# A change to a kernel

A Trainium2 kernel in raw Bass. Each change is traced through the code before it is run; then its result is given, and at the end why.

## The inputs

The reference program's inputs, by name, type and shape:

~~~text
x: float32 [32, 128, 128]
ctx_512: float32 [32, 128, 64]
g_xattn: float32 [1]
g_ffn: float32 [1]
L0_xattn_Wq: float32 [128, 1024]
L0_xattn_Wk: float32 [64, 1024]
L0_xattn_Wv: float32 [64, 1024]
L0_xattn_Wo: float32 [1024, 128]
L0_xattn_bo: float32 [128]
L0_ffn_gate_w: float32 [32, 128]
L0_ffn_gate_bias: float32 [32]
L0_ffn_expert_gate: float32 [32, 64, 128]
L0_ffn_expert_up: float32 [32, 64, 128]
L0_ffn_expert_down: float32 [32, 128, 64]
L0_ffn_shared_gate: float32 [128, 128]
L0_ffn_shared_up: float32 [128, 128]
L0_ffn_shared_down: float32 [128, 128]
~~~

## The kernel

This version passes the check below. Parts that the changes do not touch are left out, as marked.

~~~python
from contextlib import ExitStack
import concourse.bass as bass
from concourse import mybir
F32 = mybir.dt.float32
F32R = mybir.dt.float32r
BF16 = mybir.dt.bfloat16
I32 = mybir.dt.int32
ACT = mybir.ActivationFunctionType
ALU = mybir.AluOpType
AX_X = mybir.AxisListType.X
P = 128
NB = 32
D = 128
HEADS, HD, CD = 16, 64, 64
PAIRS = HEADS // 2
CB = 4
NCH = NB // CB
CT = CB * P
NE, EI = 32, 64
GROUPS, GE = 4, 8
GROUPS_TAKEN = 2
UNITS = NE // 2 + 1
# ... lines 23 to 25 left out
SCALE = float(HD) ** -0.5
ROUTED_SCALING = 2.5
EPS = 1e-5
LOWEST, PICKED = -1.0e30, 3.0e38
# ... lines 30 to 41 stand in the diff
ROUTE_LEVELS = 13
def build(nc, x, ctx_nat, ctx_t, g_xattn, g_ffn, wq_t, wk_t, wv_t, wo, bo, router_t, router_bias, experts, out):
    with ExitStack() as stack:
        def sb(name, shape, dt=F32):
            return stack.enter_context(nc.sbuf_tensor(name, shape, dt))
        def sem(name):
            return stack.enter_context(nc.semaphore(name))
        def raw(ap):
            return ap.bitcast(F32)
        def flat(ap, n):
# ... lines 52 to 58 stand in the diff
        tanh_g = sb("tanh_g", [P, 2])
        bo_bc = sb("bo_bc", [P, D])
# ... lines 61 to 63 left out
            area[:, i, :].rearrange("p (h n) -> p h n", h=PAIRS) for i in range(4))
        probs_t = area[:, 0:2, :].rearrange("p a n -> p (a n)").rearrange("p (k h n) -> p k h n", k=4, h=4)
# ... lines 66 to 73 stand in the diff
        ctx_keys = sb("ctx_keys", [P, CB, CD + 1])
        ctx_raw = sb("ctx_raw", [P, CB, P])
# ... lines 76 to 98 left out
        w_raw = sb("w_raw", [P, 2, WSTEP])
        w_hi = sb("w_hi", [P, WCOLS], F32R)
# ... lines 101 to 117 stand in the diff
        group_pick = sb("group_pick", [P, CB, 8])
        group_left = sb("group_left", [P, CB, GROUPS + 6])
        group_mask = sb("group_mask", [P, CB, GROUPS])
        masked = sb("masked", [P, CB, NE])
        expert_top = sb("expert_top", [P, CB, 8])
        expert_left = sb("expert_left", [P, CB, NE])
# ... lines 124 to 135 stand in the diff
        raw_in = [sem(f"raw_in{b}") for b in range(CB)]
        wraw_in = [sem("wraw_in0"), sem("wraw_in1")]
        maxrow_in = [sem("maxrow_in0"), sem("maxrow_in1")]
        result_free = sem("result_free")
        zeroed, const_step, const_ready = sem("zeroed"), sem("const_step"), sem("const_ready")
        neg_zeroed, neg_ready = sem("neg_zeroed"), sem("neg_ready")
        tanh_ready, bo_ready = sem("tanh_ready"), sem("bo_ready")
        fold_done, ahi_ready, alo_ready, c_ready = (
            sem("fold_done"), sem("ahi_ready"), sem("alo_ready"), sem("c_ready"))
        ln_step, xn_ready = [sem("ln_step"), sem("ln2_step")], sem("xn_ready")
        xt_done, xhi_ready, xlo_ready = sem("xt_done"), sem("xhi_ready"), sem("xlo_ready")
        g_done, ghi_ready, glo_ready = sem("g_done"), sem("ghi_ready"), sem("glo_ready")
        ctxhi_ready, ctx_ready = sem("ctxhi_ready"), sem("ctx_ready")
        warm_ready = sem("warm_ready")
        waits_passed, loads_begun = sem("waits_passed"), sem("loads_begun")
        wsplit_hi, wsplit_ready = sem("wsplit_hi"), sem("wsplit_ready")
        smax_done, max_ready = sem("smax_done"), sem("max_ready")
        maxt_done, maxt_ready = sem("maxt_done"), sem("maxt_ready")
        st_done, exp_ready = sem("st_done"), sem("exp_ready")
        u_done, inv_ready, norm_ready = sem("u_done"), sem("inv_ready"), sem("norm_ready")
# ... lines 156 to 165 stand in the diff
        y_done, result_ready = sem("y_done"), sem("result_ready")
        def wait(eng, s, value):
            if isinstance(value, int) and value <= 0:
                return
            eng.wait_ge(s, value)
# ... lines 171 to 176 left out
        def in_chunks(eng, body):
            body(0, True, False)
            with eng.Fori(1, NCH - 1) as c:
                body(c, False, False)
            body(NCH - 1, False, True)
        def in_chunk_pairs(eng, body):
            body(0, 0, True, False)
            with eng.Fori(0, NCH // 2 - 1) as i:
                body(2 * i + 1, 1, False, False)
                body(2 * i + 2, 0, False, False)
            body(NCH - 1, (NCH - 1) % 2, False, True)
        def free_of(slots, c, u):
            if u >= slots:
                return UNITS * c + u - slots + 1
            before = max(v for v in range(UNITS) if v % slots == u)
            return UNITS * c - UNITS + before + 1
        block = stack.enter_context(nc.Block())
        @block.sync
        def _(sp):
            def wait_first(s, value):
                wait(sp, s, value)
                sp.sem_inc(loads_begun, 1)
# ... lines 199 to 242 left out
            def attention(c, first, last):
                for b in range(CB):
# ... lines 245 to 252 left out
                        load_max_row(t + 1, (b + 1) % 2, t - 1)
                    if not (last and b > 0):
# ... lines 255 to 265 stand in the diff
            nc.gpsimd.memset(wk_diag, 0.0).then_inc(zeroed, 1)
# ... lines 267 to 282 stand in the diff
                wait(pool, st_done, 4 * (t - CB) + 4)
                nc.gpsimd.tensor_tensor(ctx_hi[:, b, :], ctx_raw[:, b, :], ones_col[:].broadcast_to([P, P]), ALU.mult)\
# ... lines 285 to 288 left out
            def split_weights(slot, t, nth, contexts):
                cols = bass.ds(t * WSTEP, WSTEP)
                pool.wait_ge(wraw_in[slot], 16 * nth + 16)
                pool.wait_ge(ctx_ready, contexts)
                nc.gpsimd.tensor_tensor(w_hi[:, cols], w_raw[:, slot, :], ones_col[:].broadcast_to([P, WSTEP]),
                                        ALU.mult).then_inc(wsplit_hi, 1)
# ... lines 295 to 297 left out
            def add_bias(t, c):
                pool.wait_ge(xn_ready, CB * (c + 1))
                tile = x_sb[:, bass.ds(t, 1), :].rearrange("p a d -> p (a d)")
                nc.gpsimd.tensor_tensor(tile, tile, bo_gated[:], ALU.add).then_inc(bias_added, 1)
# ... lines 302 to 313 stand in the diff
                    split_weights(b % 2, t, 2 * c + b // 2, NB if last else t + CB)
                    add_bias(t, c)
                    if not last:
                        split_context(b, t + CB, c + 1)
# ... lines 318 to 333 stand in the diff
                act.wait_ge(xt_done, i + 1)
                wait(act, g_done, 8 * i)
                nc.scalar.activation(xnt_hi[:], ut_ps[:], ACT.Copy).then_inc(xhi_ready, 1)
            def g_high(g, ring):
                for j in range(4):
                    act.wait_ge(g_done, 4 * g + j + 1)
                    wait(act, st_done, 8 * g - 8)
# ... lines 341 to 343 left out
            def max_out(t, parity, loads_before):
                act.wait_ge(maxt_done, t + 1)
                wait(act, maxrow_in[parity], 32 * loads_before)
                nc.scalar.activation(max_t[:, parity, :], small_ps[0:HEADS, 0:P], ACT.Copy).then_inc(maxt_ready, 1)
            def ut_out(t, parity, r):
                act.wait_ge(ut_done, 2 * t + r + 1)
                wait(act, attn_done, t - 1)
                nc.scalar.activation(u_t[:, parity, 4 * r:4 * r + 4, :],
# ... lines 352 to 370 stand in the diff
            nc.scalar.activation(bo_gated[:], bo_bc[:], ACT.Copy, scale=tanh_g[:, 0:1]).then_inc(bo_ready, 1)
            for i in range(2):
                act.wait_ge(fold_done, i + 1)
                half = slice(4 * i, 4 * i + 4)
                nc.scalar.activation(a_hi[:, half, :], scores_ps[i][:].rearrange("p (h n) -> p h n", h=4), ACT.Copy,
                                     scale=SCALE).then_inc(ahi_ready, 1)
            xt_high(0)
            g_high(0, 0)
            for i in range(2):
                act.wait_ge(fold_done, i + 3)
                nc.scalar.activation(c_pair[:, 4 * i:4 * i + 4, :], u_ps[i][:].rearrange("p (h n) -> p h n", h=4),
                                     ACT.Copy, scale=tanh_g[:, 0:1]).then_inc(c_ready, 1)
# ... lines 383 to 390 left out
            def attention(c, first, last):
                for b in range(CB):
# ... lines 393 to 399 left out
                    if b == 1:
                        if last:
                            x2t_out(0, ut_ps)
                        else:
# ... lines 404 to 426 stand in the diff
                nc.scalar.activation(hid_hi[:, u % SLOTS, :], hid[:, u % HIDS, :], ACT.Copy).then_inc(hidhi_ready, 1)
            def y_out(c):
                act.wait_ge(down_done, UNITS * (c + 1))
                nc.scalar.activation(y_t, y_ps[:], ACT.Copy).then_inc(yt_ready, 1)
            def experts_of(c, parity, first, last):
                for u in range(UNITS):
                    act.wait_ge(gate_done, UNITS * c + u + 1)
                    wait(act, gated_ready, free_of(2, c, u))
                    nc.scalar.activation(silu_g[:, u % 2, :], gate_ps[u % 2][:], ACT.Silu).then_inc(silu_ready, 1)
                    if u >= 2:
# ... lines 437 to 455 stand in the diff
            y_out(NCH - 1)
        @block.vector
        def _(dve):
            def wait_first(s, value):
                dve.wait_ge(s, value)
                dve.sem_inc(waits_passed, 1)
            def ln_level(which, n, t, level):
                base, stepped = LN_STEPS * n, ln_step[which]
# ... lines 464 to 489 left out
                else:
# ... lines 491 to 495 left out
                    if newton_op == 0:
                        ins = nc.vector.tensor_tensor(square, r, r, ALU.mult)
# ... lines 498 to 509 left out
            def ln2_apply(n, t):
                dve.wait_ge(ln_step[1], LN_STEPS * (n + 1))
                wait(dve, xt_done, NCH + n)
                for b in range(CB):
                    nc.vector.tensor_scalar(xn[:, b, :], x_sb[:, bass.ds(t + b, 1), :].rearrange("p a d -> p (a d)"),
                                            mean2[:, bass.ds(t + b, 1)], rstd2[:, bass.ds(t + b, 1)],
                                            ALU.subtract, ALU.mult).then_inc(xn_ready, 1)
# ... lines 517 to 526 left out
            def take_max(t, parity, h, q):
                dve.wait_ge(smax_done, 4 * t + 2 * h + q + 1)
                wait(dve, maxt_done, t - 1)
                first = q * PAIRS + 4 * h
# ... lines 531 to 544 left out
            def residual(t):
# ... lines 546 to 548 left out
                nc.vector.tensor_tensor(tile, small_ps[:, D:2 * D], tile, ALU.add).then_inc(x2_ready, 1)
            def step(ins):
                ins.then_inc(route_step, 1)
                counted[0] += 1
# ... lines 553 to 566 stand in the diff
                step(nc.vector.tensor_tensor(low, silu_low[:], low_inv, ALU.mult))
            def sigmoid_rise(c):
                so_far(c)
# ... lines 570 to 588 stand in the diff
                                             top_in_group[:, :, :, 1], ALU.add))
            def best_groups(c):
                so_far(c, alone=True)
# ... lines 592 to 600 left out
            def mask_groups(c):
                so_far(c)
                step(nc.vector.tensor_scalar(group_mask[:], group_left[:, :, 0:GROUPS], PICKED, None, ALU.is_equal))
            def mask_experts(c):
# ... lines 605 to 611 stand in the diff
                for i in range(CB):
                    step(nc.vector.max(expert_top[:, i, :], masked[:, i, :]))
            def mark_experts(c):
                so_far(c, alone=True)
                for i in range(CB):
                    step(nc.vector.match_replace(expert_left[:, i, :], expert_top[:, i, :], masked[:, i, :], PICKED))
# ... lines 618 to 624 stand in the diff
            def picked_guard(c):
                so_far(c)
                step(nc.vector.tensor_scalar(weight_sum[:, 1, :], weight_sum[:, 0, :], 1e-20, None, ALU.add))
            def picked_inverse(c):
                so_far(c)
# ... lines 630 to 664 stand in the diff
            for q in range(2):
                nc.vector.memset(raw(neg_ones[q * HD:q * HD + 1, :]), -1.0).then_inc(neg_ready, 1)
# ... lines 667 to 670 left out
            for i in range(2):
                dve.wait_ge(ahi_ready, i + 1)
                half = slice(4 * i, 4 * i + 4)
                nc.vector.scalar_tensor_tensor(a_lo[:, half, :], scores_ps[i][:].rearrange("p (h n) -> p h n", h=4), SCALE,
                                               raw(a_hi[:, half, :]), ALU.mult, ALU.subtract).then_inc(alo_ready, 1)
            xt_low(0)
            for b in range(2):
                g_low(b, b)
                for h in range(2):
# ... lines 680 to 686 stand in the diff
                    for h in range(2):
                        step_of_chunk = 2 * b + h
# ... lines 689 to 698 left out
                        if not first:
                            for level in LN2_AT.get(step_of_chunk, ()):
                                ln_level(1, c - 1, t - b - CB, level)
# ... lines 702 to 709 stand in the diff
                        for q in range(2):
                            if h == 1:
                                normalise(t, b % 2, 0, q)
                            elif not (first and b == 0):
                                normalise(t - 1, (b - 1) % 2, 1, q)
# ... lines 715 to 721 stand in the diff
            for q in range(2):
                normalise(NB - 1, (NB - 1) % 2, 1, q)
            residual(NB - 2)
            residual(NB - 1)
            def levels_at(c, parity, u, place, first, last):
                if first and place == 1 and 1 <= u <= LN_LEVELS:
# ... lines 728 to 741 stand in the diff
                dve.wait_ge(y_done, c + 1)
                dve.wait_ge(result_free, 16 * c + 16)
                nc.vector.scalar_tensor_tensor(
                    result, misc_ps[:], tanh_g[:, 1:2],
                    x_sb[:, bass.ds(CB * c, CB), :].rearrange("p b d -> p (b d)"), ALU.mult, ALU.add)\
                    .then_inc(result_ready, 1)
            def gate_up(c, u):
# ... lines 749 to 774 stand in the diff
            in_chunk_pairs(dve, experts_of)
            weigh_hidden(NCH - 1, UNITS - 1)
            result_of(NCH - 1)
        @block.tensor
        def _(pe):
            def split_product(ps, w, x, start=True, stop=True):
                (wh, wl), (xh, xl) = w, x
                nc.tensor.matmul(ps, wh, xh, start=start, stop=False)
                nc.tensor.matmul(ps, wl, xh, start=False, stop=False)
                return nc.tensor.matmul(ps, wh, xl, start=False, stop=stop)
            def transpose_norm(n, ps):
                pe.wait_ge(xn_ready, CB * n + CB)
                for i in range(CB):
                    ins = nc.tensor.transpose(ps[:, i * P:(i + 1) * P], xn[:, i, :], ident[:])
                ins.then_inc(xt_done, 1)
            def g_project(ring, chunk, bank_free):
                pe.wait_ge(xlo_ready, chunk + 1)
                for j in range(4):
# ... lines 793 to 796 left out
                    for i in range(2):
                        p = 2 * j + i
                        cols = slice(ring * 2 * P, (ring + 1) * 2 * P)
                        ins = split_product(bank[j][:, i * 2 * P:(i + 1) * 2 * P],
                                            (a_hi[:, p, :], a_lo[:, p, :]), (xnt_hi[:, cols], xnt_lo[:, cols]))
                    ins.then_inc(g_done, 1)
            def max_scores(t, b, nth, h):
# ... lines 804 to 809 left out
                for i in range(4):
                    for q in range(2):
                        ins = nc.tensor.matmul(scores_ps[q][:, i * P:(i + 1) * P],
# ... lines 813 to 839 left out
            def weigh(t, b, h, q, loads):
# ... lines 841 to 845 left out
                for i in range(4):
                    ins = nc.tensor.matmul(u_ps[q][:, i * (CD + 1):(i + 1) * (CD + 1)],
                                           probs_t[:, k, i, :], ctx_keys[:, b, :], start=True, stop=True)
                ins.then_inc(u_done, 1)
            def transpose_u(t, parity, r):
                pe.wait_ge(norm_ready, 4 * t + 2 * r + 2)
                wait(pe, ut_ready, 2 * t + r)
                for i in range(4):
                    ins = nc.tensor.transpose(ut_ps[:, i * P:(i + 1) * P],
                                              u_norm[:, parity, 4 * r + i, :, :].rearrange("p q d -> p (q d)"), ident[:])
                ins.then_inc(ut_done, 1)
            def route(c, ps):
                pe.wait_ge(x2t_ready, c + 1)
                for i in range(CB):
# ... lines 860 to 865 stand in the diff
                ps = small_ps[:, D:2 * D]
                for p in range(PAIRS):
                    ins = nc.tensor.matmul(ps, u_t[:, parity, p, :], c_pair[:, p, :], start=p == 0, stop=p == PAIRS - 1)
                ins.then_inc(attn_done, 1)
            def fold(left, right, banks):
                for i in range(2):
                    for j in range(4):
                        p = 4 * i + j
                        ins = nc.tensor.matmul(banks[i][:, j * P:(j + 1) * P], left[:, p, :], right[:, p, :],
                                               start=True, stop=True)
                    ins.then_inc(fold_done, 1)
            def keep_busy(products):
                for _ in range(products):
                    nc.tensor.matmul(small_ps[:], c_pair[:, 0, :], c_pair[:, 0:4, :], start=True, stop=True)
            pe.wait_ge(warm_ready, 1)
# ... lines 881 to 887 stand in the diff
            pe.wait_ge(wvo_in, 16 * 3)
# ... lines 889 to 899 left out
            def attention(c, first, last):
                for b in range(CB):
# ... lines 902 to 913 left out
                    if b == 1:
# ... lines 915 to 922 stand in the diff
                        project_out(t - 2, b % 2, t + 1 if last and b == CB - 1 else t + 2)
# ... lines 924 to 926 left out
                    if started:
                        if b == 1:
                            if last:
# ... lines 930 to 937 stand in the diff
                        g_project(b // 2, c + 1, ((max_ready, 4 * (t + 2) + 3), (exp_ready, 4 * t + 3)))
                    weigh(t, b, 0, 1, c + 1)
            pe.wait_ge(neg_ready, 2)
            in_chunks(pe, attention)
# ... lines 942 to 947 stand in the diff
            pe.wait_ge(x2_ready, NB - 1)
            project_out(NB - 1, (NB - 1) % 2, NB)
            def weight_halves(kind, u):
# ... lines 951 to 967 stand in the diff
                if u == 0:
                    wait(pe, yt_ready, c)
                split_product(y_ps[:], weight_halves(2, u), (hid_hi[:, u % SLOTS, :], hid_lo[:, u % SLOTS, :]),
                              start=u == 0, stop=u == UNITS - 1).then_inc(down_done, 1)
            def transpose_y(c):
                pe.wait_ge(yt_ready, c + 1)
                for i in range(CB):
                    ins = nc.tensor.transpose(misc_ps[:, i * P:(i + 1) * P], y_t[:, i * P:(i + 1) * P], ident[:])
# ... lines 976 to 1015 stand in the diff
            transpose_y(NCH - 1)
def kernel(x, ctx_512, g_xattn, g_ffn, L0_xattn_Wq, L0_xattn_Wk, L0_xattn_Wv, L0_xattn_Wo, L0_xattn_bo,
# ... lines 1018 to 1039 left out
    ins = [nc.dram_tensor(n, a.shape, F32, kind="ExternalInput").ap() for n, a in arrays.items()]
# ... lines 1041 to 1044 left out
~~~

## The check

Each version is built for the chip and then run in the instruction-level simulator with its race detector on. The run must end, and the outputs must be finite and agree with the reference within bounds. A version can fail by a data race, a semaphore race, a deadlock, NaN or inf, wrong values, a read of memory that it has not written, or a refusal by the build. The simulator fills memory that was never written with NaN and refuses most reads of bytes that still belong to an earlier tile. The race detector takes semaphore waits and drains, with what follows from them, as order. Queue order serves between TensorE's matmuls and transposes, except in the row-tile case below; on another engine it does not order a compute instruction's write after an earlier compute instruction's read, whatever the distance. It also counts as data races, when nothing orders them, two engines on one PSUM bank and 32-partition quadrant, reads included; two matmuls from different row tiles of one tiling mode into one bank and quadrant; and two Pool instructions in which different Q7 cores both read or both write the same 16 partitions, the cores being counted from each operand's start partition. A wait on an engine's compute instruction covers its earlier compute instructions. Most reads of SBUF or PSUM bytes last written under another tensor's name are refused, padding included.

## Change 1, to the kernel above

~~~diff
--- before.py
+++ after.py
@@ -30,12 +30,16 @@
 GUESS_SCALE = 1.36 * 2.0 ** -66
 NEWTON_STEPS = 3
 LN_STEPS = 2 * CB + 5 + 3 * NEWTON_STEPS
-ROUTE_STEPS = 53
+ROUTE_STEPS = 48
 WARM_UP, GAP_1, GAP_2 = 5, 2, 1
 LAG = 4
 SLOTS = 6
-ROUTE_FROM = 7
-HIDS = 3
+ROUTE_FROM, ROUTE_TO = 4, 14
+HIDS = 5
+UPS = 3
+WBC_SLOTS = 4
+WBC_GROUPS = (UNITS - 1) // 2
+WEIGHTS_AT = 14
 LN_LEVELS = 5 + 3 * NEWTON_STEPS
 LN_AT = {0: range(0, 9), 1: range(9, 12), 2: range(12, LN_LEVELS)}
 LN2_AT = {4: range(0, 6), 5: range(6, 9), 6: range(9, LN_LEVELS)}
@@ -52,7 +56,6 @@
             return ap.rearrange({3: "p a b -> p (a b)", 4: "p a b c -> p (a b c)"}[n])
         x_sb = sb("x_sb", [P, NB, D])
         ident = sb("ident", [P, P])
-        ident_bf = sb("ident_bf", [P, P], BF16)
         neg_ones = sb("neg_ones", [P, P], F32R)
         ones_col = sb("ones_col", [P, 1])
         gates = sb("gates", [P, 2])
@@ -66,8 +69,8 @@
         u_norm = area[:, 2:4, :].rearrange("p a (h q d) -> p a h q d", h=PAIRS, q=2)
         u_t = area[:, 4:6, :].rearrange("p a (h n) -> p a h n", h=PAIRS)
         tokens = area.rearrange("p a n -> p (a n)").rearrange("p (a n) -> p a n", n=CT)
-        silu_g, gated, hid = tokens[:, 0:2, :], tokens[:, 2:2 + HIDS, :], tokens[:, 2 + HIDS:2 + 2 * HIDS, :]
-        result, y_t = tokens[:, 2 + 2 * HIDS, :], tokens[:, 3 + 2 * HIDS, :]
+        silu_g, hid = tokens[:, 0:2, :], tokens[:, 2:2 + HIDS, :]
+        result, y_t = tokens[:, 2 + HIDS, :], tokens[:, 3 + HIDS, :]
         a_hi = sb("a_hi", [P, PAIRS, P], F32R)
         a_lo = sb("a_lo", [P, PAIRS, P], F32R)
         c_pair = sb("c_pair", [P, PAIRS, D])
@@ -101,17 +104,12 @@
         w_lo = sb("w_lo", [P, WCOLS], F32R)
         router_w = sb("router_w", [P, NE])
         bias_bc = sb("bias_bc", [P, NE])
-        expand = sb("expand", [3 * NE, NE // 2, P], BF16)
         x2t = sb("x2t", [P, CT])
         x2t_hi = sb("x2t_hi", [P, 2, CT], F32R)
         x2t_lo = sb("x2t_lo", [P, 2, CT], F32R)
-        logits = sb("logits", [P, CB * NE])
-        logits_low = sb("logits_low", [P, CB * NE])
         tanh_half = sb("tanh_half", [P, CB * NE])
         silu_low = sb("silu_low", [P, CB * NE])
         sig = sb("sig", [P, 5, CB * NE])
-        score = sb("score", [P, CB, NE])
-        choice = sb("choice", [P, CB, NE])
         top_in_group = sb("top_in_group", [P, CB, GROUPS, 8])
         group_score = sb("group_score", [P, CB, GROUPS + 6])
         group_top = sb("group_top", [P, CB, 8])
@@ -124,12 +122,12 @@
         weight = sb("weight", [P, 2, CB, NE])
         weight_sum = sb("weight_sum", [P, 2, CB])
         weight_inv = sb("weight_inv", [P, CB])
-        rest = sb("rest", [P, 2, CB, NE])
-        w_parts = sb("w_parts", [P, CB, 3, NE], BF16)
-        w_parts_t = sb("w_parts_t", [3 * NE, 2, CT], BF16)
+        weight_rows = sb("weight_rows", [NE, CT])
+        wbc = sb("wbc", [P, WBC_SLOTS, 2, CT])
+        rows_dram = nc.dram_tensor("rows_dram", (NCH, NE, CT), F32, kind="Internal").ap()
         bank = [stack.enter_context(nc.psum_tensor(f"bank{i}", [P, 512], F32)) for i in range(8)]
         scores_ps, st_ps, u_ps, ut_ps, small_ps = bank[0:2], bank[2:4], bank[4:6], bank[6], bank[7]
-        gate_ps, up_ps, wbc_ps, y_ps, misc_ps = bank[0:2], bank[2:4], bank[4:6], bank[6], bank[7]
+        gate_ps, up_ps, route_ps, y_ps, misc_ps = bank[0:2], bank[2:5], bank[5], bank[6], bank[7]
         x_in = [sem("x_in0"), sem("x_in1")]
         wqk_in, wvo_in, small_in = sem("wqk_in"), sem("wvo_in"), sem("small_in")
         keys_in = [sem(f"keys_in{b}") for b in range(CB)]
@@ -156,10 +154,11 @@
         ut_done, ut_ready = sem("ut_done"), sem("ut_ready")
         bias_added, attn_done, x2_ready = sem("bias_added"), sem("attn_done"), sem("x2_ready")
         x2t_ready, x2hi_ready, x2lo_ready = sem("x2t_ready"), sem("x2hi_ready"), sem("x2lo_ready")
-        logits_done, logits_ready, sig_ready = sem("logits_done"), sem("logits_ready"), sem("sig_ready")
-        route_step, parts_ready = sem("route_step"), sem("parts_ready")
-        wt_done, wt_ready = sem("wt_done"), sem("wt_ready")
-        gate_done, up_done, wbc_done = sem("gate_done"), sem("up_done"), sem("wbc_done")
+        logits_done, sig_ready = sem("logits_done"), sem("sig_ready")
+        route_step, weight_ready = sem("route_step"), sem("weight_ready")
+        wt_done, wt_ready, rows_out = sem("wt_done"), sem("wt_ready"), sem("rows_out")
+        wbc_in = [sem(f"wbc_in{slot}") for slot in range(WBC_SLOTS)]
+        gate_done, up_done = sem("gate_done"), sem("up_done")
         silu_ready, gated_ready = sem("silu_ready"), sem("gated_ready")
         hid_ready, hidhi_ready, hidlo_ready = sem("hid_ready"), sem("hidhi_ready"), sem("hidlo_ready")
         down_done, yt_ready = sem("down_done"), sem("yt_ready")
@@ -255,11 +254,40 @@
                         wait_first(u_done, 4 * t)
                         load_keys((b - 1) % CB, t - 1 + CB)
             in_chunks(sp, attention)
-            sp.sem_inc(result_free, 16)
-            with sp.Fori(0, NCH) as c:
+            def store_rows(c):
+                wait_first(wt_ready, c + 1)
+                sp.dma_start(rows_dram[bass.ds(c, 1), :, :].rearrange("a e n -> (a e) n"), weight_rows[:])\
+                    .then_inc(rows_out, 16)
+            def load_group(c, g):
+                if g == 0:
+                    wait_first(rows_out, 16 * c + 16)
+                if g >= WBC_SLOTS:
+                    wait_first(hid_ready, UNITS * c + 2 * (g - WBC_SLOTS) + 3)
+                elif not isinstance(c, int) or c > 0:
+                    wait_first(hid_ready, UNITS * (c - 1) + 2 * (g + WBC_GROUPS - WBC_SLOTS) + 3)
+                for i in range(2):
+                    picked = rows_dram[bass.ds(c, 1), 4 * g + i:4 * g + i + 3:2, :].broadcast_to([EI, 2, CT])
+                    sp.dma_start(wbc[i * EI:(i + 1) * EI, g % WBC_SLOTS, :, :], picked)\
+                        .then_inc(wbc_in[g % WBC_SLOTS], 16)
+            def store_result(c):
                 wait_first(result_ready, c + 1)
                 sp.dma_start(out_dram[:, bass.ds(c * CB, CB), :], result.rearrange("p (b d) -> p b d", b=CB))\
                     .then_inc(result_free, 16)
+            def experts_of(c, first, last):
+                for g in range(WBC_SLOTS, WBC_GROUPS):
+                    if g == WBC_GROUPS - 1 and not first:
+                        store_result(c - 1)
+                    load_group(c, g)
+                if not last:
+                    store_rows(c + 1)
+                    for g in range(WBC_SLOTS):
+                        load_group(c + 1, g)
+            sp.sem_inc(result_free, 16)
+            store_rows(0)
+            for g in range(WBC_SLOTS):
+                load_group(0, g)
+            in_chunks(sp, experts_of)
+            store_result(NCH - 1)
             sp.wait_ge(result_free, 16 * NCH + 16)
         @block.gpsimd
         def _(pool):
@@ -267,16 +295,13 @@
             nc.gpsimd.memset(wv_diag, 0.0).then_inc(zeroed, 1)
             nc.gpsimd.memset(ones_col[:], 1.0).then_inc(const_step, 1)
             nc.gpsimd.memset(ident[:], 0.0).then_inc(const_step, 1)
-            nc.gpsimd.memset(ident_bf[:], 0.0).then_inc(const_step, 1)
-            nc.gpsimd.memset(expand[:], 0.0).then_inc(const_step, 1)
             nc.gpsimd.memset(raw(max_rows[:]), 0.0).then_inc(const_ready, 1)
             nc.gpsimd.memset(ctx_keys[:, :, CD:CD + 1], 1.0).then_inc(const_ready, 1)
             nc.gpsimd.memset(group_score[:], LOWEST).then_inc(const_ready, 1)
             nc.gpsimd.memset(group_pick[:], LOWEST).then_inc(const_ready, 1)
-            pool.wait_ge(const_step, 4)
-            for m in (ident, ident_bf):
-                nc.gpsimd.affine_select(out=m[:], in_=m[:], compare_op=ALU.not_equal, fill=1.0, base=0,
-                                        pattern=[[-1, P]], channel_multiplier=1).then_inc(const_ready, 1)
+            pool.wait_ge(const_step, 2)
+            nc.gpsimd.affine_select(out=ident[:], in_=ident[:], compare_op=ALU.not_equal, fill=1.0, base=0,
+                                    pattern=[[-1, P]], channel_multiplier=1).then_inc(const_ready, 1)
             def split_context(b, t, c):
                 pool.wait_ge(raw_in[b], 32 * c + 32)
                 wait(pool, bias_added, t - CB + 1)
@@ -302,12 +327,7 @@
             for b in range(CB):
                 split_context(b, b, 0)
             pool.wait_ge(ctx_ready, CB)
-            for part in range(3):
-                picks = expand[part * NE:(part + 1) * NE].rearrange("j u (e i) -> j u e i", e=2)
-                nc.gpsimd.affine_select(out=picks, in_=picks, compare_op=ALU.not_equal, fill=1.0, base=0,
-                                        pattern=[[-2, NE // 2], [-1, 2], [0, EI]], channel_multiplier=1)\
-                    .then_inc(const_ready, 1)
-            pool.wait_ge(const_ready, 9)
+            pool.wait_ge(const_ready, 5)
             def attention(c, first, last):
                 for b in range(CB):
                     t = CB * c + b
@@ -318,16 +338,21 @@
             pool.wait_ge(bo_ready, 1)
             pool.wait_ge(x_in[1], 16)
             in_chunks(pool, attention)
-            def experts_low(c):
+            def x2t_low(c, parity):
+                pool.wait_ge(x2hi_ready, c + 1)
+                nc.gpsimd.tensor_tensor(x2t_lo[:, parity, :], x2t[:], raw(x2t_hi[:, parity, :]), ALU.subtract)\
+                    .then_inc(x2lo_ready, 1)
+            def experts_low(c, parity, first, last):
                 for u in range(UNITS):
                     n = UNITS * c + u
                     pool.wait_ge(hidhi_ready, n + 1)
                     wait(pool, down_done, free_of(SLOTS, c, u))
                     nc.gpsimd.tensor_tensor(hid_lo[:, u % SLOTS, :], hid[:, u % HIDS, :], raw(hid_hi[:, u % SLOTS, :]),
                                             ALU.subtract).then_inc(hidlo_ready, 1)
-            experts_low(0)
-            with pool.Fori(1, NCH) as c:
-                experts_low(c)
+                    if u == 4 and not last:
+                        x2t_low(c + 1, 1 - parity)
+            x2t_low(0, 0)
+            in_chunk_pairs(pool, experts_low)
         @block.scalar
         def _(act):
             def xt_high(i):
@@ -352,19 +377,17 @@
                                      ut_ps[:].rearrange("p (h n) -> p h n", h=4), ACT.Copy).then_inc(ut_ready, 1)
             def x2t_out(c, ps=misc_ps):
                 act.wait_ge(xt_done, NCH + c + 1)
+                wait(act, x2lo_ready, c)
                 nc.scalar.activation(x2t[:], ps[:], ACT.Copy).then_inc(x2t_ready, 1)
             def x2t_high(c, parity):
                 act.wait_ge(x2t_ready, c + 1)
                 wait(act, up_done, UNITS * (c - 1))
                 nc.scalar.activation(x2t_hi[:, parity, :], x2t[:], ACT.Copy).then_inc(x2hi_ready, 1)
-            def logits_out(c, ps=misc_ps):
+            def sigmoids(c, ps=route_ps):
                 act.wait_ge(logits_done, c + 1)
-                nc.scalar.activation(logits[:], ps[:, 0:CB * NE], ACT.Copy).then_inc(logits_ready, 1)
-            def sigmoids(c):
-                act.wait_ge(logits_ready, c + 1)
-                nc.scalar.activation(tanh_half[:], logits[:], ACT.Tanh, scale=0.5).then_inc(sig_ready, 1)
+                nc.scalar.activation(tanh_half[:], ps[:, 0:CB * NE], ACT.Tanh, scale=0.5).then_inc(sig_ready, 1)
                 act.wait_ge(route_step, ROUTE_STEPS * c + 1)
-                nc.scalar.activation(silu_low[:], logits_low[:], ACT.Silu).then_inc(sig_ready, 1)
+                nc.scalar.activation(silu_low[:], ps[:, CB * NE:2 * CB * NE], ACT.Silu).then_inc(sig_ready, 1)
             act.wait_ge(small_in, 16 * 5)
             nc.scalar.activation(tanh_g[:], gates[:], ACT.Tanh).then_inc(tanh_ready, 1)
             act.wait_ge(tanh_ready, 1)
@@ -404,23 +427,22 @@
                             xt_high(c + 1)
                     if last and b == 2:
                         x2t_high(0, 0)
-                        logits_out(0, ut_ps)
                     exp_of(t, 1, 0)
                     exp_of(t, 1, 1)
                     if last and b == 2:
-                        sigmoids(0)
+                        sigmoids(0, scores_ps[1])
                     if not (first and b == 0):
                         ut_out(t - 1, (b - 1) % 2, 1)
                     if b % 2 == 1 and not last:
                         g_high(2 * c + 2 + b // 2, b // 2)
+            def weights_out(c, ps=misc_ps):
+                act.wait_ge(wt_done, c + 1)
+                wait(act, rows_out, 16 * c)
+                nc.scalar.activation(weight_rows[:], ps[0:NE, :], ACT.Copy).then_inc(wt_ready, 1)
             in_chunks(act, attention)
-            for r in range(2):
-                ut_out(NB - 1, (NB - 1) % 2, r)
-            def weights_out(c, parity):
-                act.wait_ge(wt_done, c + 1)
-                wait(act, wbc_done, (UNITS - 1) * (c - 1))
-                nc.scalar.activation(w_parts_t[:, parity, :], misc_ps[:].bitcast(BF16)[0:3 * NE, 0:CT], ACT.Copy)\
-                    .then_inc(wt_ready, 1)
+            ut_out(NB - 1, (NB - 1) % 2, 0)
+            weights_out(0, up_ps[1])
+            ut_out(NB - 1, (NB - 1) % 2, 1)
             def hidden_high(c, u):
                 act.wait_ge(hid_ready, UNITS * c + u + 1)
                 wait(act, down_done, free_of(SLOTS, c, u))
@@ -437,19 +459,17 @@
                         hidden_high(c, u - 2)
                     elif not first:
                         hidden_high(c - 1, UNITS - 2 + u)
-                    if u == 0:
-                        weights_out(c, parity)
                     if u == LAG - 1 and not first:
                         y_out(c - 1)
                     if not last:
+                        if u == 1:
+                            x2t_out(c + 1)
                         if u == 2:
-                            x2t_out(c + 1)
+                            x2t_high(c + 1, 1 - parity)
                         if u == 3:
-                            x2t_high(c + 1, 1 - parity)
-                        if u == 4:
-                            logits_out(c + 1)
-                        if u == 6:
                             sigmoids(c + 1)
+                        if u == WEIGHTS_AT + 1:
+                            weights_out(c + 1)
             in_chunk_pairs(act, experts_of)
             for u in (UNITS - 2, UNITS - 1):
                 hidden_high(NCH - 1, u)
@@ -553,14 +573,19 @@
             def so_far(c, alone=False):
                 (wait_first if alone else dve.wait_ge)(route_step, ROUTE_STEPS * c + counted[0])
             counted = [0]
-            def logits_below(c):
-                counted[0] = 0
-                dve.wait_ge(logits_ready, c + 1)
-                step(nc.vector.tensor_scalar(logits_low[:], logits[:], -1.0, None, ALU.min))
+            routed = [route_ps]
+            def quarter(i):
+                return routed[0][:, i * CB * NE:(i + 1) * CB * NE]
+            def by_tile(ap):
+                return ap.rearrange("p (b e) -> p b e", e=NE)
+            def logits_below(c, ps=route_ps):
+                counted[0], routed[0] = 0, ps
+                dve.wait_ge(logits_done, c + 1)
+                step(nc.vector.tensor_scalar(quarter(1), quarter(0), -1.0, None, ALU.min))
             low_inv, high, low, rise, risen = (sig[:, i, :] for i in range(5))
             def sigmoid_high(c):
                 dve.wait_ge(sig_ready, 2 * c + 2)
-                step(nc.vector.reciprocal(low_inv, logits_low[:]))
+                step(nc.vector.reciprocal(low_inv, quarter(1)))
                 step(nc.vector.tensor_scalar(high, tanh_half[:], 0.5, 0.5, ALU.mult, ALU.add))
             def sigmoid_low(c):
                 so_far(c)
@@ -570,19 +595,19 @@
                 step(nc.vector.tensor_tensor(rise, high, low, ALU.subtract))
             def sigmoid_risen(c):
                 so_far(c)
-                step(nc.vector.scalar_tensor_tensor(risen, logits[:], -1.0, rise, ALU.is_gt, ALU.mult))
+                step(nc.vector.scalar_tensor_tensor(risen, quarter(0), -1.0, rise, ALU.is_gt, ALU.mult))
             def scores_of(c):
                 so_far(c)
-                step(nc.vector.tensor_tensor(flat(score[:], 3), low, risen, ALU.add))
+                step(nc.vector.tensor_tensor(quarter(2), low, risen, ALU.add))
             def choices(c):
                 so_far(c)
-                step(nc.vector.tensor_tensor(choice[:], score[:], bias_bc[:].unsqueeze(1).broadcast_to([P, CB, NE]),
-                                             ALU.add))
+                step(nc.vector.tensor_tensor(by_tile(quarter(3)), by_tile(quarter(2)),
+                                             bias_bc[:].unsqueeze(1).broadcast_to([P, CB, NE]), ALU.add))
             def best_in_groups(c):
                 so_far(c, alone=True)
                 for i in range(CB):
                     for g in range(GROUPS):
-                        step(nc.vector.max(top_in_group[:, i, g, :], choice[:, i, g * GE:(g + 1) * GE]))
+                        step(nc.vector.max(top_in_group[:, i, g, :], by_tile(quarter(3))[:, i, g * GE:(g + 1) * GE]))
             def group_scores(c):
                 so_far(c)
                 step(nc.vector.tensor_tensor(group_score[:, :, 0:GROUPS], top_in_group[:, :, :, 0],
@@ -605,7 +630,7 @@
                 so_far(c)
                 step(nc.vector.tensor_tensor(
                     flat(masked[:], 3).rearrange("p (b e) -> p b e", e=GE),
-                    flat(choice[:], 3).rearrange("p (b e) -> p b e", e=GE),
+                    quarter(3).rearrange("p (b e) -> p b e", e=GE),
                     flat(group_mask[:], 3).unsqueeze(2).broadcast_to([P, CB * GROUPS, GE]), ALU.mult))
             def best_experts(c):
                 so_far(c, alone=True)
@@ -618,7 +643,7 @@
             def picked_scores(c):
                 so_far(c)
                 step(nc.vector.scalar_tensor_tensor(flat(weight[:, 0], 3), flat(expert_left[:], 3), PICKED,
-                                                    flat(score[:], 3), ALU.is_equal, ALU.mult))
+                                                    quarter(2), ALU.is_equal, ALU.mult))
             def picked_sum(c):
                 so_far(c)
                 step(nc.vector.tensor_reduce(weight_sum[:, 0, :], weight[:, 0], AX_X, ALU.add))
@@ -630,35 +655,15 @@
                 step(nc.vector.reciprocal(weight_inv[:], weight_sum[:, 1, :]))
             def weights_of(c):
                 so_far(c)
-                step(nc.vector.scalar_tensor_tensor(weight[:, 1], weight[:, 0], ROUTED_SCALING,
-                                                    weight_inv[:].unsqueeze(2).broadcast_to([P, CB, NE]),
-                                                    ALU.mult, ALU.mult))
-            def first_part(c):
-                so_far(c)
+                assert counted[0] == ROUTE_STEPS
                 wait(dve, wt_done, c)
-                step(nc.vector.tensor_copy(w_parts[:, :, 0, :], weight[:, 1]))
-            def first_rest(c):
-                so_far(c)
-                step(nc.vector.tensor_tensor(rest[:, 0], weight[:, 1], w_parts[:, :, 0, :], ALU.subtract))
-            def second_part(c):
-                so_far(c)
-                step(nc.vector.tensor_copy(w_parts[:, :, 1, :], rest[:, 0]))
-            def second_rest(c):
-                so_far(c)
-                step(nc.vector.tensor_tensor(rest[:, 1], rest[:, 0], w_parts[:, :, 1, :], ALU.subtract))
-            def third_part(c):
-                so_far(c)
-                nc.vector.tensor_copy(w_parts[:, :, 2, :], rest[:, 1]).then_inc(parts_ready, 1)
-                assert counted[0] == ROUTE_STEPS
+                nc.vector.scalar_tensor_tensor(weight[:, 1], weight[:, 0], ROUTED_SCALING,
+                                               weight_inv[:].unsqueeze(2).broadcast_to([P, CB, NE]),
+                                               ALU.mult, ALU.mult).then_inc(weight_ready, 1)
             route_levels = (
                 logits_below, sigmoid_high, sigmoid_low, sigmoid_rise, sigmoid_risen, scores_of, choices,
                 best_in_groups, group_scores, best_groups, take_groups, mark_groups, mask_groups, mask_experts,
-                best_experts, mark_experts, picked_scores, picked_sum, picked_guard, picked_inverse, weights_of,
-                first_part, first_rest, second_part, second_rest, third_part)
-            def x2t_low(c, parity):
-                dve.wait_ge(x2hi_ready, c + 1)
-                nc.vector.tensor_tensor(x2t_lo[:, parity, :], x2t[:], raw(x2t_hi[:, parity, :]), ALU.subtract)\
-                    .then_inc(x2lo_ready, 1)
+                best_experts, mark_experts, picked_scores, picked_sum, picked_guard, picked_inverse, weights_of)
             nc.vector.memset(c_pair[:, 0:4, :], 0.0).then_inc(warm_ready, 1)
             nc.vector.memset(raw(neg_ones[:]), 0.0).then_inc(neg_zeroed, 1)
             dve.wait_ge(neg_zeroed, 1)
@@ -680,7 +685,7 @@
                     for q in range(2):
                         take_max(b, b, h, q)
             dve.wait_ge(x_in[1], 16)
-            dve.wait_ge(const_ready, 9)
+            dve.wait_ge(const_ready, 5)
             def attention(c, first, last):
                 for b in range(CB):
                     t = CB * c + b
@@ -702,8 +707,6 @@
                         if last:
                             if step_of_chunk == 1:
                                 ln2_apply(0, 0)
-                            if step_of_chunk == 5:
-                                x2t_low(0, 0)
                             if b == CB - 1:
                                 for level in route_levels[1 + ROUTE_LEVELS * h:1 + ROUTE_LEVELS * (h + 1)]:
                                     level(0)
@@ -715,7 +718,7 @@
                         if step_of_chunk == 2 and not last:
                             xt_low(c + 1)
                         if step_of_chunk == 5 and last:
-                            route_levels[0](0)
+                            route_levels[0](0, scores_ps[1])
                     if b % 2 == 1 and not last:
                         g_low(2 * c + 2 + b // 2, b // 2)
             in_chunks(dve, attention)
@@ -728,14 +731,10 @@
                     ln_level(1, NCH - 1, NB - CB, u - 1)
                 if last:
                     return
-                if u == 0 and place == 1:
-                    ln2_apply(c + 1, CB * (c + 1))
-                if u == 4 and place == 1:
-                    x2t_low(c + 1, 1 - parity)
-                if u == 5 and place == 1:
+                if u == 3 and place == 1:
                     route_levels[0](c + 1)
-                at, places, levels = 2 * (u - ROUTE_FROM) + place, 2 * (UNITS - ROUTE_FROM), len(route_levels) - 1
-                if at >= 0:
+                at, places, levels = 2 * (u - ROUTE_FROM) + place, 2 * (ROUTE_TO - ROUTE_FROM), len(route_levels) - 1
+                if 0 <= at < places:
                     for level in route_levels[1 + at * levels // places:1 + (at + 1) * levels // places]:
                         level(c + 1)
             def result_of(c):
@@ -749,26 +748,30 @@
                 n = UNITS * c + u
                 dve.wait_ge(silu_ready, n + 1)
                 dve.wait_ge(up_done, n + 1)
-                wait(dve, hid_ready, free_of(HIDS, c, u))
-                nc.vector.tensor_tensor(gated[:, u % HIDS, :], silu_g[:, u % 2, :], up_ps[u % 2][:], ALU.mult)\
+                nc.vector.tensor_tensor(up_ps[u % UPS][:], silu_g[:, u % 2, :], up_ps[u % UPS][:], ALU.mult)\
                     .then_inc(gated_ready, 1)
             def weigh_hidden(c, u):
                 dve.wait_ge(gated_ready, UNITS * c + u + 1)
                 wait(dve, hidlo_ready, free_of(HIDS, c, u))
                 if u == 0:
-                    nc.vector.tensor_copy(hid[:, u % HIDS, :], gated[:, u % HIDS, :]).then_inc(hid_ready, 1)
+                    ins = nc.vector.tensor_copy(hid[:, u % HIDS, :], up_ps[u % UPS][:])
                 else:
-                    dve.wait_ge(wbc_done, (UNITS - 1) * c + u)
-                    nc.vector.tensor_tensor(hid[:, u % HIDS, :], gated[:, u % HIDS, :], wbc_ps[u % 2][:], ALU.mult)\
-                        .then_inc(hid_ready, 1)
+                    group, i = divmod(u - 1, 2)
+                    dve.wait_ge(wbc_in[group % WBC_SLOTS], 32 * (WBC_GROUPS // WBC_SLOTS * c + group // WBC_SLOTS + 1))
+                    ins = nc.vector.tensor_tensor(hid[:, u % HIDS, :], up_ps[u % UPS][:], wbc[:, group % WBC_SLOTS, i, :],
+                                                  ALU.mult)
+                ins.then_inc(hid_ready, 1)
             def experts_of(c, parity, first, last):
                 for u in range(UNITS):
+                    if u == 0:
+                        if not first:
+                            weigh_hidden(c - 1, UNITS - 1)
+                        if not last:
+                            ln2_apply(c + 1, CB * (c + 1))
                     gate_up(c, u)
                     levels_at(c, parity, u, 0, first, last)
                     if u > 0:
                         weigh_hidden(c, u - 1)
-                    elif not first:
-                        weigh_hidden(c - 1, UNITS - 1)
                     levels_at(c, parity, u, 1, first, last)
                     if u == 6 and not first:
                         result_of(c - 1)
@@ -860,6 +863,11 @@
                     ins = nc.tensor.matmul(ps[:, i * NE:(i + 1) * NE], x2t[:, i * P:(i + 1) * P], router_w[:],
                                            start=True, stop=True)
                 ins.then_inc(logits_done, 1)
+            def transpose_weights(c, ps):
+                pe.wait_ge(weight_ready, c + 1)
+                for i in range(CB):
+                    ins = nc.tensor.transpose(ps[0:NE, i * P:(i + 1) * P], weight[:, 1, i, :], ident[:])
+                ins.then_inc(wt_done, 1)
             def project_out(t, parity, maxima):
                 pe.wait_ge(ut_ready, 2 * t + 2)
                 pe.wait_ge(maxt_ready, maxima)
@@ -881,7 +889,7 @@
             keep_busy(WARM_UP)
             pe.wait_ge(wqk_in, 16 * 3)
             fold(wq_pair, wk_diag, scores_ps)
-            pe.wait_ge(const_ready, 6)
+            pe.wait_ge(const_ready, 5)
             transpose_norm(0, ut_ps)
             keep_busy(GAP_1)
             g_project(0, 0, ((glo_ready, -2), (glo_ready, -2)))
@@ -915,8 +923,7 @@
                         pe.wait_ge(ut_ready, 2 * t - 1)
                         transpose_norm(c + 1, ut_ps)
                     if last and b == 2:
-                        pe.wait_ge(ut_ready, 2 * t - 1)
-                        route(0, ut_ps)
+                        route(0, scores_ps[1])
                     if last and b == CB - 1:
                         pe.wait_ge(x2_ready, t - 2)
                     if not (first and b < 2):
@@ -930,8 +937,6 @@
                                 pe.wait_ge(x2t_ready, 1)
                             else:
                                 pe.wait_ge(xlo_ready, c + 2)
-                        if last and b == 2:
-                            pe.wait_ge(logits_ready, 1)
                         transpose_u(t - 1, (b - 1) % 2, 1)
                     weigh(t, b, 0, 0, c + 1)
                     if b % 2 == 1 and not last:
@@ -942,6 +947,8 @@
             transpose_u(NB - 1, (NB - 1) % 2, 0)
             for q in range(2):
                 weigh(NB - 1, CB - 1, 1, q, NCH)
+            pe.wait_ge(exp_ready, 4 * NB)
+            transpose_weights(0, up_ps[1])
             pe.wait_ge(x2_ready, NB - 2)
             project_out(NB - 2, NB % 2, NB)
             transpose_u(NB - 1, (NB - 1) % 2, 1)
@@ -951,17 +958,6 @@
                 cols = slice(kind * FW + u * P, kind * FW + (u + 1) * P)
                 return w_hi[:, cols], w_lo[:, cols]
             x2_halves = [(x2t_hi[:, i, :], x2t_lo[:, i, :]) for i in range(2)]
-            def transpose_weights(c):
-                pe.wait_ge(parts_ready, c + 1)
-                pe.wait_ge(x2_ready, NB)
-                pe.wait_ge(logits_ready, c + 1)
-                if not isinstance(c, int) or c > 1:
-                    pe.wait_ge(result_ready, c - 1)
-                ps = misc_ps[:].bitcast(BF16)
-                for i in range(CB):
-                    ins = nc.tensor.transpose(ps[0:3 * NE, i * P:(i + 1) * P],
-                                              w_parts[:, i, :, :].rearrange("p a e -> p (a e)"), ident_bf[:])
-                ins.then_inc(wt_done, 1)
             def down(c, u):
                 n = UNITS * c + u
                 pe.wait_ge(hidlo_ready, n + 1)
@@ -976,40 +972,42 @@
                 ins.then_inc(y_done, 1)
             def experts_of(c, parity, first, last):
                 for u in range(UNITS):
-                    n = UNITS * c + u
                     if u == 0:
                         pe.wait_ge(x2lo_ready, c + 1)
                     wait(pe, silu_ready, free_of(2, c, u))
                     split_product(gate_ps[u % 2][:], weight_halves(0, u), x2_halves[parity]).then_inc(gate_done, 1)
-                    wait(pe, gated_ready, free_of(2, c, u))
-                    split_product(up_ps[u % 2][:], weight_halves(1, u), x2_halves[parity]).then_inc(up_done, 1)
-                    if u > 0:
-                        if u == 1:
-                            pe.wait_ge(wt_ready, c + 1)
-                        wait(pe, hid_ready, free_of(2, c, u))
-                        nc.tensor.matmul(wbc_ps[u % 2][:], expand[:, u - 1, :], w_parts_t[:, parity, :],
-                                         start=True, stop=True).then_inc(wbc_done, 1)
+                    if first and u == 1:
+                        pe.wait_ge(wt_ready, 1)
+                    wait(pe, hid_ready, free_of(UPS, c, u))
+                    split_product(up_ps[u % UPS][:], weight_halves(1, u), x2_halves[parity]).then_inc(up_done, 1)
                     if u >= LAG:
                         down(c, u - LAG)
                     elif not first:
                         down(c - 1, UNITS - LAG + u)
-                    if u == 0:
-                        transpose_weights(c)
-                    if u == 1 and not last:
-                        pe.wait_ge(wt_ready, c + 1)
+                    if u == 0 and not last:
+                        if not first:
+                            pe.wait_ge(wt_ready, c + 1)
                         transpose_norm(NCH + c + 1, misc_ps)
-                    if u == 3 and not last:
-                        route(c + 1, misc_ps)
+                    if u == 2 and not last:
+                        if not first:
+                            pe.wait_ge(weight_ready, c + 1)
+                        route(c + 1, route_ps)
                     if u == 5 and not first:
                         if last:
                             pe.wait_ge(wt_ready, c + 1)
                         else:
-                            pe.wait_ge(logits_ready, c + 2)
+                            pe.wait_ge(x2t_ready, c + 2)
                         transpose_y(c - 1)
-            pe.wait_ge(exp_ready, 4 * NB)
+                    if u == WEIGHTS_AT and not last:
+                        if first:
+                            pe.wait_ge(x2t_ready, 2)
+                        else:
+                            pe.wait_ge(result_ready, c)
+                        transpose_weights(c + 1, misc_ps)
+            pe.wait_ge(weight_ready, 1)
+            pe.wait_ge(x2_ready, NB)
             pe.wait_ge(ut_ready, 2 * NB)
             pe.wait_ge(wsplit_ready, NB)
-            pe.wait_ge(const_ready, 9)
             in_chunk_pairs(pe, experts_of)
             for u in range(UNITS - LAG, UNITS):
                 down(NCH - 1, u)
~~~

### Trace

1. Hunks in order.
- Constants: `ROUTE_STEPS` 48, `ROUTE_FROM, ROUTE_TO` 4, 14, `HIDS` 5, `UPS` 3, `WBC_SLOTS` 4, `WBC_GROUPS` 8, `WEIGHTS_AT` 14.
- SBUF: `ident_bf`, `gated`, `expand`, `logits`, `logits_low`, `score`, `choice`, `rest`, `w_parts`, `w_parts_t` go. `weight_rows` [32, 512], `wbc` [128, 4, 2, 512] and DRAM `rows_dram` come.
- Banks: `up_ps` 2 to 4, `route_ps` 5.
- Semaphores: `logits_ready`, `parts_ready`, `wbc_done` go; `weight_ready`, `rows_out`, four `wbc_in` come.
- SP: `store_rows`, `load_group`, `store_result`.
- Pool: fewer constants; `x2t_low` moves here.
- ACT: `sigmoids` reads PSUM; `weights_out` writes `weight_rows`; unit positions move.
- DVE: routing works in `quarter(0..3)` of a bank; `gate_up` writes `up_ps` in place; `weigh_hidden` reads `wbc`.
- PE: `route` into bank 1, then bank 5; new `transpose_weights`; new waits.

2. Counts. The removed steps are those of `weights_of`, `first_part`, `first_rest`, `second_part` and `second_rest`: 53 − 5 = 48, which matches the assert. `const_step` gets two increments and is awaited at 2. `const_ready` gets four memsets and one `affine_select`, 5, as Pool, DVE and PE wait. There are 21 `route_levels`. In attention, h = 0 runs [1:14] and h = 1 the rest. In the expert phase `places` = 20 and `levels` = 20, one level per place, with `weights_of` at u = 13, place 1.

3. Space and legality. `tokens` is used up to index 8, against 9 before. SBUF gains 16384 + 2048 bytes and loses 256 + 4096 + 1024 + 1024 + 1024 + 768 + 2048 = 10240, net 8192. The total cannot be formed, since allocations are left out. The Trainium skill, "PSUM — Partial Sum Buffer", allows a VectorE instruction one PSUM tensor input and 4-byte writes. `choices` pairs `quarter(2)` with SBUF `bias_bc`, `gate_up` pairs `silu_g` with `up_ps`, `weigh_hidden` pairs `up_ps` with `wbc`; all PSUM outputs are fp32. Pool's `x2t_low` touches SBUF only. The broadcast in `load_group` repeats the source, and each destination element is named once.

4. `wbc` contents and slots. Group g, half i, takes rows 4g+i and 4g+i+2. Unit u = 2g+j+1 reads `wbc[:, g % 4, j, :]`, so partitions of half i hold expert 2(u−1)+i, the pairing of the old `expand` pattern. The DVE wait is 32·(2c + g//4 + 1): 32 for (0,0), 64 for (0,4), 96 for (1,0), 512 for (7,7). Each load adds 2 × 16. The last reader of group g raises `hid_ready` to 17c+2g+3. `load_group(0,4)` waits 3, the last reader of group 0; `load_group(1,3)` waits 17, the last reader of group 7. A new pair is issued only after the earlier wait passed, so each count has one meaning.

5. `rows_dram` and `weight_rows`. `store_rows(c)` waits `wt_ready` c+1; `load_group(c, 0)` waits `rows_out` 16c+16 before any read of chunk c. `weights_out(c)` waits `rows_out` 16c before overwriting. All 32 rows are written by the copy from `ps[0:NE, :]`, whose four column blocks `transpose_weights` fills.

6. Can SP block the pipeline? `store_result(c-1)` needs `result_of` at DVE u = 6, and group 7 behind it is first read for unit 15. `store_rows(c+1)` needs ACT u = 15, PE u = 14 and DVE u = 13, which need groups up to 6, already issued. `load_group(c+1, 3)` needs `weigh_hidden(c, 16)`, run at the head of chunk c+1 with group 7 loaded. No cycle forms.

7. `up_ps` ring. `free_of(3, c, u)` gives 17c−1, 17c, 17c−2 for u = 0, 1, 2, the `hid_ready` counts of units 15, 16, 14 of chunk c−1, the last users of those banks. For u = 3 it is 17c+1. In chunk 0 the values are skipped. Bank 4 (`u_ps[0]`) is covered by `pe.wait_ge(x2_ready, NB)`, bank 3 by `pe.wait_ge(wt_ready, 1)` at u = 1, bank 2 by `pe.wait_ge(exp_ready, 4 * NB)`. `weigh_hidden` waits `gated_ready` before reading the in-place product.

8. `misc_ps` and `x2t`. Bank 7 is used in the order `transpose_norm` (after `wt_ready` c+1), `x2t_out`, `transpose_y` (after `x2t_ready` c+2), `result_of`, `transpose_weights` (after `result_ready` c, or `x2t_ready` 2), `weights_out`. Every hand-over has its wait. `x2t_out(c)` waits `x2lo_ready` c, so Pool's read of `x2t` is finished. Pool's write of `x2t_lo` follows `x2hi_ready`, which follows `up_done` for the previous user of that parity.

9. PE writes into the routing bank. `route(c+1, route_ps)` waits `weight_ready` c+1, which covers all DVE routing of chunk c and, through `sig_ready` 2c+2, both ACT reads. Bank 1 returns to `gate_ps[1]` after `pe.wait_ge(weight_ready, 1)`. Whether `route(0, scores_ps[1])` follows the last `take_max` read of bank 1 depends on lines left out.

10. Readers of the routing bank. With `logits_out` and `logits_ready` gone, two engines wait on the same event.
- ACT: `act.wait_ge(logits_done, c + 1)`, then Tanh reads `ps[:, 0:CB * NE]`.
- DVE: `dve.wait_ge(logits_done, c + 1)`, then `tensor_scalar(quarter(1), quarter(0), -1.0, None, ALU.min)` reads columns 0 to 127 and writes 128 to 255 of that bank, on all 128 partitions.

The PSUM page cited in step 3 states that ScalarE and VectorE on one bank and quadrant collide even at disjoint columns and even read against read; the check counts this as a data race. Is either access ordered before the other?

11. Tanh before the min? DVE would need `sig_ready` 2c+1 or a later ACT instruction. Its only wait on `sig_ready` is 2c+2 in `sigmoid_high`, after the min. Every later ACT instruction stands behind `act.wait_ge(route_step, ROUTE_STEPS * c + 1)`, which needs the min itself. This direction has no order.

12. The min before Tanh? Expert chunk 0, routing chunk 1, bank 5. DVE issues the min at u = 3, place 1, after `gate_up(0,3)` and `weigh_hidden(0,2)`, that is at `gated_ready` 4 and `hid_ready` 3. ACT at u = 3 has waited `gate_done` 4, `gated_ready` 2, `hid_ready` 2 and `logits_done` 2. PE up to `gate_done` 4 has waited on `silu_ready` 2, on `xn_ready` from u = 0 and on `x2t_ready` 2. All of these precede the min. For c = 3, `y_out(2)` adds `down_done` 51, which rests on units of chunk 2; the last routed chunk, c = 6, has the same shape. The pair is unordered on every trip. The same two lines meet on bank 1 for chunk 0, where ACT's preceding waits are left out.

13. The Silu read of `quarter(1)` follows `route_step` 48c+1, and DVE returns to the bank only after `sig_ready` 2c+2, so that second ACT access is ordered on both sides.

14. Weighing. Counts, slots, DMA semaphores and the other bank hand-overs close, and the printed operands are legal. The Tanh read and the DVE min share one bank with no order between them: certain on bank 5 in expert chunk 0, possible earlier on bank 1. The open point of step 9 would be of the same kind. A refusal for space would come first but cannot be shown. The forecast is a data race, a PSUM bank conflict between ScalarE and VectorE.

Verdict before the run: it fails with a data race (chance of passing: 4 in 100).

### Result

The version failed with a data race.

~~~text
PsumBankConflict: PSUM bank conflict (core 0): DVE READ(bank1) and the earlier Activation READ(bank1) both use PSUM bank 1, partitions 0-31, and nothing orders them: the earlier instruction is Activation instruction #296 and engine DVE is only synchronized with Activation instructions through #292.
Prior Instruction I-1613 : ACT Activation wait:S[logits_done]>=1 out=[dt.float32@tanh_half_set:[[128, 128], [1, 128]]] in=[dt.float32@bank1_set:[[512, 128], [1, 128]], 0, 0.5, 0] func=ActivationFunctionType.Tanh  update:S[sig_ready]++1
Current Instruction I-3194 : DVE TensorScalarPtr wait:S[logits_done]>=1 out=[dt.float32@bank1_set+128:[[512, 128], [1, 128]]] in=[dt.float32@bank1_set:[[512, 128], [1, 128]], -1] op0=AluOpType.min reverse0=False op1=AluOpType.bypass reverse1=False apply_transpose=False is_tensor_scalar_addr=False is_scalar_tensor_tensor=False is_tensor_tensor_scan=False negate_second_output=False  update:S[route_step]++1
~~~

## Trying a fix

Steps 10 to 12 found this fault: the message pairs Activation #296, the Tanh read of bank1, with the DVE min, both waiting only `logits_done` >= 1; DVE is synchronized through #292. Putting the existing `route_step` wait before Tanh orders both banks' uses without making DVE wait longer.

~~~diff
--- before.py
+++ after.py
@@ -386,6 +386,6 @@
             def sigmoids(c, ps=route_ps):
                 act.wait_ge(logits_done, c + 1)
+                act.wait_ge(route_step, ROUTE_STEPS * c + 1)
                 nc.scalar.activation(tanh_half[:], ps[:, 0:CB * NE], ACT.Tanh, scale=0.5).then_inc(sig_ready, 1)
-                act.wait_ge(route_step, ROUTE_STEPS * c + 1)
                 nc.scalar.activation(silu_low[:], ps[:, CB * NE:2 * CB * NE], ACT.Silu).then_inc(sig_ready, 1)
             act.wait_ge(small_in, 16 * 5)
~~~

The min raises `route_step` to 48c+1 before either ACT access, and DVE returns to the bank only after `sig_ready` 2c+2, so both directions are ordered. No count or space changes. ACT already needed this wait before Silu and the min never needs Tanh, so no deadlock cycle is added. The remaining risk is a fault hidden behind this one, in the expert phase or in lines left out. Chance of passing: 77 in 100.

The patched version passed the check.

The pass confirms that the moved wait orders Tanh after the min on bank 1 and bank 5; the patched version was not run on a chip. It cures the fault and keeps the whole change. It gives up Tanh running before the min. "Without making DVE wait longer" is false as written: the min is not delayed, but `sigmoid_high` waits `sig_ready` 2c + 2, and Tanh now starts only after the min.

## Why change 1 failed

The rule that decides the case is in the check and in the Trainium skill, "PSUM — Partial Sum Buffer": two engines may not use one bank and 32-partition quadrant unordered, reads included. In the passing kernel `logits_out` alone read the logits from PSUM, and later readers used the SBUF copy `logits` behind `logits_ready`. On a chip an overlap would raise `PSUM_COLLISION` and can give wrong reads (not run on a chip).

The trace in hindsight. Steps 10 to 12 decided it. Step 12 says "the last routed chunk, c = 6"; the last routed chunk is 7, routed during expert chunk 6. Step 14 held bank 1 "possible", because ACT's waits there are left out; the run met it first. The failing run did not reach the bank 5 instance, and the same moved wait orders it. Step 3's space total and step 9's doubt about `route(0, scores_ps[1])` rested on left-out lines; the patched version keeps both unchanged, so the build and the simulator object to neither.

To carry over. When a change drops the SBUF copy of a matmul result and lets ScalarE and VectorE both work in one PSUM bank and 32-partition quadrant, check that semaphore waits order their accesses against each other, directly or through a chain over another engine. A shared wait on TensorE's semaphore orders both after the matmul but not against each other, even for reads or disjoint columns.
